# Gated cross-attention followed by a gated, fake-quantised LoRA feed-forward layer

A Trainium2 kernel in raw Bass, and a series of changes to it. Each change is traced through the code, then its result is given.

Keys and values of every batch are projected first and parked in `k_scr` and `v_scr`; an attention pipeline then runs `B * G` units of `HG` heads each. In a unit, the `KT` steps let the tensor engine issue score chunks for later units (`chunks_ahead`), the next step's scores (`sweep2`) and the product with the values (`multiply_v`), while scalar takes exponentials, vector reduces maxima and normalises, and Pool splits maxima and spreads values. Units `G - 2` and `G - 1` of the last batch also run `prepare`, which fake-quantises the feed-forward weights, folds in the LoRA terms and starts the feed-forward layer. A tail then runs the rest of it, ending in `finish` and `store_out`. Each engine follows its own program order, and only semaphore counts order one engine against another.

## The inputs

The reference program's inputs, by name, type and shape:

~~~text
x: float32 [8, 256, 128]
ctx_1024: float32 [8, 1601, 128]
mask_SxS2_fk0: float32 [256, 1601]
g_xattn: float32 [1]
g_ffn: float32 [1]
L0_xattn_Wq: float32 [128, 128]
L0_xattn_bq: float32 [128]
L0_xattn_Wk: float32 [128, 128]
L0_xattn_bk: float32 [128]
L0_xattn_Wv: float32 [128, 128]
L0_xattn_bv: float32 [128]
L0_xattn_Wo: float32 [128, 128]
L0_xattn_bo: float32 [128]
L0_ffn_W_fc: float32 [512, 128]
L0_ffn_b_fc: float32 [512]
L0_ffn_A_fc: float32 [16, 128]
L0_ffn_B_fc: float32 [512, 16]
L0_ffn_W_proj: float32 [128, 512]
L0_ffn_b_proj: float32 [128]
L0_ffn_A_proj: float32 [16, 512]
L0_ffn_B_proj: float32 [128, 16]
~~~

## The kernel

This version passes the check below. Parts that the changes do not touch are left out, as marked.

~~~python
import concourse.bass as bass
from concourse import mybir
from contextlib import ExitStack
def flamingo_block(nc, io):
    fp32, bf16, i32 = mybir.dt.float32, mybir.dt.bfloat16, mybir.dt.int32
    ALU = mybir.AluOpType
    ACT = mybir.ActivationFunctionType
    AX = mybir.AxisListType
    B, S, D = io["x"].shape
    KEYS = io["ctx_1024"].shape[1]
    F = io["L0_ffn_W_fc"].shape[0]
    RANK = io["L0_ffn_A_fc"].shape[0]
    P = 128
    NH, HD = 16, D // 16
    HG = 4
    G = NH // HG
    QT = S // P
    KT = -(-KEYS // P)
    TAIL = KEYS - (KT - 1) * P
    BANK = 512
    HALF = (KEYS + 1) // 2
    PARTS = 3
    K_PART = [0, 1, 2, 0, 1, 0]
    Q_PART = [0, 0, 0, 1, 1, 2]
    TERMS = len(K_PART)
    TR = TERMS * HD
    XR = 2 * PARTS
    KR = XR + TR
    FC = F // P
    TOK = B * S
    QSCALE = float(HD) ** -0.5
    BIG = 3.0e38
    PLAIN_TOP = 1024.0
    EPS = 1e-5
    QMAX = 127.0
    MAGIC = 1.5 * 2.0 ** 23
    CHUNKS = 2 * QT * HG
    LEAD = 5
    O_STEP, OT_STEP, Y_STEP = 2, 5, 7
    LN_STEPS = (0, 2, 4, 6, 8, 12)
    PREPARE = 9
    MX_STEP = 10
    def key_rows(t):
        return P if t < KT - 1 else TAIL
    def settled(eng, sem_, value):
        eng.wait_ge(sem_, value)
        eng.sem_inc(passed, 1)
    def cuts(width):
        return [(a, min(a + BANK, width)) for a in range(0, width, BANK)]
    with ExitStack() as ctx:
        def sb(name, shape, dt):
            return ctx.enter_context(nc.sbuf_tensor(name, shape, dt))
        def sem(name):
            return ctx.enter_context(nc.semaphore(name))
        ps = ctx.enter_context(nc.psum_tensor("ps", [P, 8, BANK], fp32))
        def bank(n):
            return ps[:, n, :]
        k_op = sb("k_op", [P, G * HG * KEYS], bf16)
        q1_op = sb("q1_op", [P, G, HG, S], bf16)
        q2_op = sb("q2_op", [P, G, HG * S], bf16)
        v_in = sb("v_in", [P, KT, D], fp32)
        v_op = sb("v_op", [P, G, KT, HG, 32], fp32)
        mask_q = sb("mask_q", [P, QT, KEYS], fp32)
        maskT = sb("maskT", [P, KT, PARTS, S], bf16)
        x_all = sb("x_all", [P, QT + B * QT, D], fp32)
        x_sb = x_all[:, QT:, :]
        work = sb("work", [P, B * G * S], fp32)
        pt = sb("pt", [P, 4, HG * S], fp32)
        junk = sb("junk", [P, HALF], fp32)
        w_qkv = sb("w_qkv", [P, 3, D], fp32)
# ... lines 71 to 156 left out
        k_scr = nc.dram_tensor("k_scr", [B, NH, PARTS, HD, KEYS], bf16, kind="Internal").ap()
        q_scr = nc.dram_tensor("q_scr", [NH, TERMS, HD, B * S], bf16, kind="Internal").ap()
        v_scr = nc.dram_tensor("v_scr", [B, KT, P, D], fp32, kind="Internal").ap()
# ... lines 160 to 227 left out
        inv_ready = sem("inv_ready")
        o_norm = sem("o_norm")
        oT_ps = sem("oT_ps")
        oT_ready = sem("oT_ready")
# ... lines 232 to 245 left out
        out_ps = sem("out_ps")
        out_ready = sem("out_ready")
        out_stored = [sem(f"out_stored{p}") for p in range(2)]
        block = ctx.enter_context(nc.Block())
        TT = (KT + 3) // 4
        CH = cuts(KEYS)
        def chunks_ahead(half):
            def pos(n):
                return CHUNKS * (n + 2 * LEAD) // (2 * KT)
            return range(pos(half), pos(half + 1))
        def tiles(ap, n_):
            return ap[:, QT * n_:QT * (n_ + 1), :] if isinstance(n_, int) else ap[:, bass.ds(QT * n_, QT), :]
        FIRST = CHUNKS * 2 * LEAD // (2 * KT)
        @block.sync
        def _(sp):
# ... lines 261 to 278 left out
            def load_ctx(b, p):
                full = (KT - 1) * P
                sp.dma_start(ctx_in[:, p, 0:KT - 1, :],
                             io["ctx_1024"][b, 0:full, :].rearrange("(t p) d -> p t d", p=P)).then_inc(ctx_loaded[p], 16)
                sp.dma_start(ctx_in[0:TAIL, p, KT - 1, :], io["ctx_1024"][b, full:KEYS, :]).then_inc(ctx_loaded[p], 16)
            def store_kv(b, p):
                for a in range(PARTS):
                    sp.dma_start(k_scr[b, :, a, :, :], k_pool[:, p, a, :]).then_inc(kv_stored[p], 16)
                sp.dma_start(v_scr[b, 0:KT - 1, :, :].rearrange("t p d -> p t d"), v_out[:, p, 0:KT - 1, :]).then_inc(kv_stored[p], 16)
                sp.dma_start(v_scr[b, KT - 1, 0:TAIL, :], v_out[0:TAIL, p, KT - 1, :]).then_inc(kv_stored[p], 16)
# ... lines 289 to 291 left out
            def zero_rows(g):
                sp.dma_start(kv_k[KR:P, g, :, :], zeros_src).then_inc(zeroed[g], 16)
            zeros_src = q1_op[KR:P, :, :, :].rearrange("r g h s -> r (g h s)")[:, 0:KEYS].unsqueeze(1).to_broadcast([P - KR, HG, KEYS])
            sp.wait_ge(ext_flag, 1)
            def first_rows(g):
                sp.dma_start(kv_k[0:XR, g, :, :], extf[:, :].unsqueeze(1).to_broadcast([XR, HG, KEYS])).then_inc(ext_out[g], 16)
# ... lines 298 to 300 left out
            def leave(b, p):
                settled(sp, k_split, b + 1 + 2)
                settled(sp, v_ev, TT * (b + 1) + 2)
                store_kv(b, p)
            with sp.Fori(0, B // 2 - 1) as i:
                for p in range(2):
                    settled(sp, ctxT_ps, TT * (2 * i + p + 1))
                    load_ctx(2 * i + p + 2, p)
                    leave(2 * i + p, p)
            for p in range(2):
                leave(B - 2 + p, p)
            def load_unit(b, g):
                h0 = HG * g
                for r0, np_ in ((0, 3), (3, 2), (5, 1)):
                    sp.dma_start(kv_k[XR + HD * r0:XR + HD * (r0 + np_), g, :, :],
                                 k_scr[b, h0:h0 + HG, 0:np_, :, :].rearrange("h a d k -> (a d) h k")).then_inc(kq_loaded[g], 16)
                src = q_scr[h0:h0 + HG, :, :, bass.ds(b * S, S)].rearrange("h t d s -> (t d) h s")
                sp.dma_start(q1_op[XR:KR, g, :, :], src).then_inc(kq_loaded[g], 16)
                sp.dma_start(q2_op[XR:KR, g, :].rearrange("r (h s) -> r h s", h=HG), src).then_inc(kq_loaded[g], 16)
            def load_v(b):
                sp.dma_start(v_in[:, 0:KT - 1, :], v_scr[b, 0:KT - 1, :, :].rearrange("t p d -> p t d")).then_inc(v_loaded, 16)
                sp.dma_start(v_in[0:TAIL, KT - 1, :], v_scr[b, KT - 1, 0:TAIL, :]).then_inc(v_loaded, 16)
            sp.wait_ge(kv_stored[0], 80 * 2)
            load_unit(0, 0)
            load_unit(0, 1)
            load_v(0)
            for p in range(2):
                sp.wait_ge(kv_stored[p], 80 * (B // 2 + 1))
            for g in range(2, G):
                zero_rows(g)
                first_rows(g)
                load_unit(0, g)
            sp.dma_start(wf_in.rearrange("p (c d) -> p c d", c=FC), io["L0_ffn_W_fc"].rearrange("(c p) d -> p c d", p=P)).then_inc(weights_loaded, 16)
            sp.dma_start(wp_in, io["L0_ffn_W_proj"]).then_inc(weights_loaded, 16)
            sp.dma_start(a_pj, io["L0_ffn_A_proj"]).then_inc(weights_loaded, 16)
            with sp.Fori(1, B) as i:
                for g in range(G):
                    if g == 2:
                        settled(sp, v_op_ready, G * i)
                        load_v(i)
                    settled(sp, o_done, G * i + g + 1)
                    load_unit(i, g)
            def store_out(b, p):
                sp.dma_start(io["out"][b].rearrange("(t p) d -> p t d", p=P), out_sb[:, p, :, :]).then_inc(out_stored[p], 16)
            with sp.Fori(0, B // 2) as i:
                for p in range(2):
                    settled(sp, out_ready, 2 * i + p + 1 + 1)
                    store_out(2 * i + p, p)
            for p in range(2):
                sp.wait_ge(out_stored[p], 16 * (B // 2 + 1))
        @block.gpsimd
        def _(pool):
            n = [0]
            def link(ins):
                n[0] += 1
                ins.then_inc(pool_chain, 1)
                pool.wait_ge(pool_chain, n[0])
            nc.gpsimd.memset(half_neg[:, :], -0.5)
            link(nc.gpsimd.memset(ident[:, :], 0.0))
            link(nc.gpsimd.affine_select(out=ident[:, :], in_=ident[:, :], compare_op=ALU.not_equal, fill=1.0,
                                         base=0, pattern=[[-1, P]], channel_multiplier=1))
            nc.gpsimd.tensor_copy(identb[:, :], ident[:, :]).then_inc(consts, 1)
            link(nc.gpsimd.memset(ones_m[:, :], 0.0))
            nc.gpsimd.memset(ones_m[0:PARTS, :], 1.0).then_inc(consts, 1)
            nc.gpsimd.memset(ones_f[:, :], 1.0).then_inc(consts, 1)
            nc.gpsimd.memset(ext[:, :], 1.0).then_inc(consts, 1)
            nc.gpsimd.memset(q1_op[:, :, :, :], 0.0).then_inc(consts, 1)
            link(nc.gpsimd.memset(q2_op[:, :, :], 0.0))
            nc.gpsimd.memset(q2_op[0:XR, :, :], 1.0).then_inc(consts, 1)
            pool.wait_ge(ln_ready, 1)
            link(nc.gpsimd.tensor_scalar(ln_var[:, :], ln_var[:, :], 1.0 / D, EPS, ALU.mult, ALU.add))
            nc.gpsimd.tensor_tensor(ln_rstd[:, :], ln_var[:, :], half_neg[:, :], ALU.pow).then_inc(rstd_ready, 1)
            for t0, t1 in ((0, KT - 1), (KT - 1, KT)):
                rows = P if t0 == 0 else TAIL
                full = mT_full[0:rows, t0 * S:t1 * S].rearrange("p (t s) -> p t s", s=S)
                res = mT_res[0:rows, t0 * S:t1 * S].rearrange("p (t s) -> p t s", s=S)
                if t0 == 0:
# ... lines 378 to 389 left out
                                    ALU.add).then_inc(bo_ready, 1)
            for p in range(2):
                pool.wait_ge(kv_stored[p], 80 * (B // 2 + 1))
            nc.gpsimd.memset(x_all[:, 0:QT, :], 0.0).then_inc(work_set, 1)
            nc.gpsimd.memset(work[:, 0:2 * S + QT * D], 1.0).then_inc(work_set, 1)
            link(nc.gpsimd.memset(v_op[:, :, :, :, :], 0.0))
            nc.gpsimd.memset(v_op[:, :, :, :, HD:HD + 1], 1.0).then_inc(v_op_set, 1)
            pool.wait_ge(v_op_set, 1)
            def spread_v(b, g):
                src = v_in[:, :, HD * HG * g:HD * HG * (g + 1)].rearrange("p t (h d) -> p t h d", h=HG)
                nc.gpsimd.tensor_copy(v_op[:, g, 0:KT - 1, :, 0:HD], src[:, 0:KT - 1])
                nc.gpsimd.tensor_copy(v_op[0:TAIL, g, KT - 1, :, 0:HD], src[0:TAIL, KT - 1]).then_inc(v_op_ready, 1)
            def split_max(u, par):
                settled(pool, mx_ready, u + 1)
                nc.gpsimd.tensor_copy(mx_bf[:, par, :, 0], mx_neg[:, par, :]).then_inc(mx_split, 1)
                pool.wait_ge(mx_split, 4 * u + 1)
                nc.gpsimd.tensor_tensor(mx_res[:, par, :], mx_neg[:, par, :], mx_bf[:, par, :, 0], ALU.subtract).then_inc(mx_split, 1)
                settled(pool, mx_split, 4 * u + 2)
                nc.gpsimd.tensor_copy(mx_bf[:, par, :, 1], mx_res[:, par, :]).then_inc(mx_split, 1)
                pool.wait_ge(mx_split, 4 * u + 3)
                nc.gpsimd.tensor_tensor(mx_bf[:, par, :, 2], mx_res[:, par, :], mx_bf[:, par, :, 1], ALU.subtract).then_inc(mx_split, 1)
            def rstd(n_):
                settled(pool, var2, n_ + 1)
                nc.gpsimd.tensor_scalar(l_var[:, :], l_sum[:, :], 1.0 / D, EPS, ALU.mult, ALU.add).then_inc(rstd2, 1)
                pool.wait_ge(rstd2, 2 * n_ + 1)
                nc.gpsimd.tensor_tensor(l_rstd[:, :], l_var[:, :], half_neg[:, 0:QT], ALU.pow).then_inc(rstd2, 1)
                xm = tiles(x_all, n_)
                nc.gpsimd.tensor_tensor(xm, xm, b_pj[:, :].unsqueeze(1).to_broadcast([P, QT, D]), ALU.add).then_inc(x_out, 1)
            def unit(i, g, last):
                u = G * i + g
                if g == 1:
                    rstd(i)
                if last and g == G - 1:
                    return
                nxt = G * i + g + 1
                split_max(nxt, (g + 1) % 2)
                if g == G - 1:
                    pool.wait_ge(v_loaded, 32 * (i + 2))
                settled(pool, o_done, nxt + 1)
                spread_v(i + (g + 1) // G, (g + 1) % G)
            split_max(0, 0)
            pool.wait_ge(v_loaded, 32)
            spread_v(0, 0)
            with pool.Fori(0, B - 1) as i:
                for g in range(G):
                    unit(i, g, False)
            for g in range(G):
                unit(B - 1, g, True)
            rstd(B)
        @block.scalar
        def _(act):
            act.dma_start(gates[:, 0:1], io["g_xattn"].rearrange("(a d) -> a d", a=1).to_broadcast([P, 1])).then_inc(ffn_loaded, 16)
            act.dma_start(gates[:, 1:2], io["g_ffn"].rearrange("(a d) -> a d", a=1).to_broadcast([P, 1])).then_inc(ffn_loaded, 16)
            act.dma_start(a_fc[:, :], io["L0_ffn_A_fc"]).then_inc(ffn_loaded, 16)
            act.dma_start(bl_fc[:, :, :], io["L0_ffn_B_fc"].rearrange("(c p) r -> p c r", p=P)).then_inc(ffn_loaded, 16)
            act.dma_start(bl_pj[:, :], io["L0_ffn_B_proj"]).then_inc(ffn_loaded, 16)
            act.dma_start(b_fc[:, :], io["L0_ffn_b_fc"].rearrange("(c p) -> p c", p=P),
                          allow_slow_non_contiguous=True).then_inc(ffn_loaded, 16)
            act.dma_start(b_pj[:, :], io["L0_ffn_b_proj"].rearrange("(a d) -> a d", a=1).to_broadcast([P, D])).then_inc(ffn_loaded, 16)
            act.wait_ge(ffn_loaded, 112)
            act.activation(tgates[:, :], gates[:, :], ACT.Tanh).then_inc(tanh_ready, 1)
# ... lines 451 to 471 left out
                    def take_ctx(c):
                        m = TT * b + c
                        lo, hi = CH[c]
                        act.wait_ge(v_ps, m + 1)
                        act.wait_ge(ctxT_ps, m + 1)
                        act.activation(ctxT[:, p, lo:hi], bank(c % 2)[:, 0:hi - lo], ACT.Copy).then_inc(ctxT_sb, 1)
                    def take_k(c):
                        m = TT * b + c
                        lo, hi = CH[c]
                        act.wait_ge(k_ps, m + 1)
                        act.activation(k_full[:, p, lo:hi], bank(2 + c % 2)[:, 0:hi - lo], ACT.Identity, bias=b_qk[:, 1:2])
                        act.activation(k_pool[:, p, 0, lo:hi], bank(2 + c % 2)[:, 0:hi - lo], ACT.Identity, bias=b_qk[:, 1:2]).then_inc(k_ev, 1)
# ... lines 484 to 490 left out
            def take_max(u, g):
                act.wait_ge(mxT_ps, u + 1)
                act.activation(q2_op[0:PARTS, g, :], bank(6 + g % 2)[:, :].bitcast(bf16)[0:PARTS, :], ACT.Copy).then_inc(mxT_sb, 1)
            def unit(i, g, last):
                for t in range(KT):
                    step = KT * (G * i + g) + t
                    r = key_rows(t)
                    slot = (KT * g + t) % 4
                    for h in range(2):
                        if h == 0:
                            act.wait_ge(pv_done, step + 1)
                        act.wait_ge(s2_ready, 2 * step + h + 1)
                        act.activation(pt[0:r, slot, h * BANK:(h + 1) * BANK], bank(4 + h)[0:r, :], ACT.Exp).then_inc(exp_done, 1)
                    if t == MX_STEP + 1 and not (last and g == G - 1):
                        take_max(G * i + g + 1, (g + 1) % G)
            take_max(0, 0)
            with act.Fori(0, B - 1) as i:
                for g in range(G):
                    unit(i, g, False)
            for g in range(G):
                unit(B - 1, g, True)
            act.wait_ge(pv_done, KT * G * B + 4)
            with act.Fori(0, B // 2) as i:
                for p in range(2):
                    for c in range(FC):
                        if c % 2 == 0:
                            act.wait_ge(h_ps, FC // 2 * (2 * i + p) + c // 2 + 1)
                        act.activation(hT[:, p, c, :], bank(2 * p + c // 2)[:, (c % 2) * S:(c % 2 + 1) * S], ACT.Gelu,
                                       bias=b_fc[:, c:c + 1]).then_inc(h_sb, 1)
        @block.vector
        def _(dve):
            n = [0]
            def link(ins):
                n[0] += 1
                ins.then_inc(dve_chain, 1)
                dve.wait_ge(dve_chain, n[0])
            for s_, d_ in ((ctxT_sb, 2), (k_ev, 2), (v_ps, 8), (v_ev, 2), (k_split, 2), (pv_done, 4), (o_done, 4),
                           (kv_stored[0], 80), (kv_stored[1], 80), (out_stored[0], 16), (out_stored[1], 16),
                           (o_norm, 1), (out_ready, 1)):
                dve.sem_inc(s_, d_)
            def bc(ap):
                return ap.unsqueeze(2).to_broadcast([P, B * QT, D])
            dve.wait_ge(x_loaded, 16)
            link(nc.vector.reduce_sum(ln_sum[:, :], x_sb[:, :, :], AX.X))
            link(nc.vector.tensor_scalar(ln_mean[:, :], ln_sum[:, :], 1.0 / D, None, ALU.mult))
            link(nc.vector.tensor_tensor(qc[:, :, :], x_sb[:, :, :], bc(ln_mean[:, :]), ALU.subtract))
            link(nc.vector.tensor_tensor(qsq[:, :, :], qc[:, :, :], qc[:, :, :], ALU.mult))
            nc.vector.reduce_sum(ln_var[:, :], qsq[:, :, :], AX.X).then_inc(ln_ready, 1)
            dve.wait_ge(mask_loaded, 32)
            link(nc.vector.tensor_scalar(mask0[:, :], mask0[:, :], -BIG, BIG, ALU.max, ALU.min))
            nc.vector.tensor_scalar(mask_q[:, :, :], mask_q[:, :, :], -BIG, BIG, ALU.max, ALU.min).then_inc(clamp, 1)
            dve.wait_ge(rstd_ready, 1)
            nc.vector.tensor_tensor(qn[:, :, :], qc[:, :, :], bc(ln_rstd[:, :]), ALU.mult).then_inc(xn_ready, 1)
            link(nc.vector.tensor_copy(m0_hi[0:1, 0:KEYS], mask0[0:1, :]))
            link(nc.vector.tensor_tensor(m0_res[0:1, :], mask0[0:1, :], m0_hi[0:1, 0:KEYS], ALU.subtract))
            link(nc.vector.tensor_copy(m0_hi[0:1, KEYS:2 * KEYS], m0_res[0:1, :]))
            nc.vector.tensor_tensor(m0_hi[0:1, 2 * KEYS:3 * KEYS], m0_res[0:1, :], m0_hi[0:1, KEYS:2 * KEYS], ALU.subtract).then_inc(m0_split, 1)
            dve.wait_ge(clamp, 1)
            flat = qsq[:, :, :].rearrange("p t d -> p (t d)")
            for t in range(QT):
                link(nc.vector.tensor_tensor(flat[:, 0:KEYS], mask_q[:, t, :], mask0[:, :], ALU.not_equal))
                link(nc.vector.tensor_reduce(rng[:, t:t + 1], flat[:, 0:KEYS], AX.X, ALU.max))
            link(nc.vector.reduce_max(rng[:, 2:3], mask0[:, :], AX.X))
            link(nc.vector.tensor_scalar(rng[:, 3:4], rng[:, 2:3], PLAIN_TOP, None, ALU.is_gt))
            link(nc.vector.tensor_scalar(rng[:, 2:3], rng[:, 2:3], -PLAIN_TOP, None, ALU.is_lt))
            nc.vector.tensor_reduce(stat_m[:, :], rng[:, :], AX.X, ALU.max).then_inc(flag_part, 1)
            dve.wait_ge(flag_ps, 1)
            nc.vector.reduce_max(flag_t[:, :], bank(5)[0:1, 0:P], AX.X).then_inc(flag_row, 1)
            dve.wait_ge(flag_row, 1)
# ... lines 560 to 593 left out
            def chunk(i, g, c):
# ... lines 595 to 599 left out
                two = ps[:, 2 * half:2 * half + 2, :].rearrange("p a n -> p (a n)")
                settled(dve, s1_ready, pos + 1)
                nc.vector.tensor_tensor_reduce(out=two[:, 0:width], in0=two[:, 0:width],
                                               in1=mask_q[:, qh % QT, lo:lo + width], scale=1.0, scalar=-3.4e38,
# ... lines 604 to 609 left out
            def normalise(u, slot):
                turned = bank(6 + slot % 2)[:, S:2 * S].rearrange("p (t j r) -> p t j r", t=QT, j=HG)
                dve.wait_ge(o_norm, u + 1)
                settled(dve, o_turned, u + 1)
                nc.vector.reciprocal(o_inv[:, :, :], turned[:, :, :, HD]).then_inc(inv_ready, 1)
                dve.wait_ge(inv_ready, u + 1)
                nc.vector.tensor_tensor(o_q[:, :, HG * HD * slot:HG * HD * (slot + 1)].rearrange("p t (j d) -> p t j d", j=HG),
                                        turned[:, :, :, 0:HD], o_inv[:, :, :].unsqueeze(3).to_broadcast([P, QT, HG, HD]),
                                        ALU.mult).then_inc(o_norm, 1)
            def take_oT(n_):
                dve.wait_ge(oT_ps, n_ + 1)
                nc.vector.tensor_copy(oT, bank(7)[:, 0:S]).then_inc(oT_ready, 1)
            def take_y(n_):
                dve.wait_ge(y_ps, n_ + 1)
                nc.vector.scalar_tensor_tensor(out=tiles(x_all, n_), in0=bank(7)[:, S:S + QT * D].rearrange("p (t d) -> p t d", t=QT),
                                               scalar=tgates[:, 0:1], in1=tiles(x_all, n_),
                                               op0=ALU.mult, op1=ALU.add).then_inc(mid_ready, 1)
            def norm_step(n_, k):
                xm = tiles(x_all, n_)
                if k == 0:
                    settled(dve, mid_ready, n_ + 1)
                    nc.vector.reduce_sum(l_mean[:, :], xm, AX.X).then_inc(ln2, 1)
                elif k == 1:
                    dve.wait_ge(ln2, 4 * n_ + 1)
                    nc.vector.tensor_scalar(l_mean[:, :], l_mean[:, :], 1.0 / D, None, ALU.mult).then_inc(ln2, 1)
                elif k == 2:
                    dve.wait_ge(ln2, 4 * n_ + 2)
                    nc.vector.tensor_tensor(x_c, xm, l_mean[:, :].unsqueeze(2).to_broadcast([P, QT, D]), ALU.subtract).then_inc(ln2, 1)
                elif k == 3:
                    dve.wait_ge(ln2, 4 * n_ + 3)
                    nc.vector.tensor_tensor(x_q, x_c, x_c, ALU.mult).then_inc(ln2, 1)
                elif k == 4:
                    dve.wait_ge(ln2, 4 * n_ + 4)
                    nc.vector.reduce_sum(l_sum[:, :], x_q, AX.X).then_inc(var2, 1)
                else:
                    dve.wait_ge(rstd2, 2 * n_ + 2)
                    nc.vector.tensor_tensor(tiles(x_n, n_), x_c, l_rstd[:, :].unsqueeze(2).to_broadcast([P, QT, D]),
                                            ALU.mult).then_inc(xn2_ready, 1)
            def stage(b, p=None):
                p = b % 2 if p is None else p
                settled(dve, xn2_ready, b + 2)
                nc.vector.tensor_copy(x_nS[:, p, :, :], tiles(x_n, b + 1)).then_inc(stage_ready, 1)
            def take_x(b, p=None):
                p = b % 2 if p is None else p
                dve.wait_ge(xT2_ps, b + 1)
                nc.vector.tensor_copy(x_nT[:, p, :], bank(6)[:, 0:S]).then_inc(xT2_sb, 1)
            def finish(b, p=None, i=0):
                p = b % 2 if p is None else p
                i = b // 2 if isinstance(b, int) else i
                dve.wait_ge(out_stored[p], 16 * (i + 1))
                dve.wait_ge(x_out, b + 2)
                dve.wait_ge(out_ps, b + 1)
                nc.vector.scalar_tensor_tensor(out=out_sb[:, p, :, :], in0=bank(4 + p)[:, 0:QT * D].rearrange("p (t d) -> p t d", t=QT),
                                               scalar=tgates[:, 1:2], in1=tiles(x_all, b + 1),
                                               op0=ALU.mult, op1=ALU.add).then_inc(out_ready, 1)
            def quantise(k, w, r_):
                link(nc.vector.tensor_scalar(wf_a, w, inv_s[:, 2 + k:3 + k], MAGIC, ALU.mult, ALU.add))
                link(nc.vector.tensor_scalar(wf_b, wf_a, -MAGIC, -QMAX - 1.0, ALU.add, ALU.max))
                link(nc.vector.tensor_scalar(wf_a, wf_b, QMAX, inv_s[:, k:k + 1], ALU.min, ALU.mult))
                link(nc.vector.tensor_tensor(wf_b, wf_a, w, ALU.subtract))
                nc.vector.tensor_tensor(r_, wf_b, w, ALU.add).then_inc(wq_ready, 1)
                dve.wait_ge(wq_ready, 1 + k)
            def prepare(t):
                if t == PREPARE:
                    dve.wait_ge(weights_loaded, 48)
                    link(nc.vector.tensor_reduce(stat[:, 0:1], wf_in, AX.X, ALU.max, apply_absolute_value=True))
                    nc.vector.tensor_reduce(stat[:, 1:2], wp_in, AX.X, ALU.max, apply_absolute_value=True).then_inc(stat_ready, 1)
                    dve.wait_ge(lora_ps, 1)
                    nc.vector.tensor_scalar(blT_fc, bank(0)[0:RANK, :], 2.0, None, ALU.mult).then_inc(lora_sb, 1)
                    dve.wait_ge(lora_ps, 2)
                    nc.vector.tensor_scalar(blT_pj[:, :], bank(1)[0:RANK, 0:D], 2.0, None, ALU.mult).then_inc(lora_sb, 1)
                    dve.wait_ge(stat_ps, 1)
                    link(nc.vector.reduce_max(stat_t[:, :], bank(2)[0:2, 0:P], AX.X))
                    nc.vector.tensor_scalar(stat_d[:, :], ident[0:2, 0:2], stat_t[:, 0:1], None, ALU.mult).then_inc(stat_diag, 1)
                if t == PREPARE + 3:
                    dve.wait_ge(stat_ps, 2)
                    link(nc.vector.tensor_copy(allstat[:, :], bank(2)[:, 0:2]))
                    link(nc.vector.tensor_scalar(inv_s[:, 0:2], allstat[:, :], 1.0 / QMAX, None, ALU.mult))
                    link(nc.vector.reciprocal(inv_s[:, 2:4], inv_s[:, 0:2]))
                    quantise(0, wf_in, wf_r)
                    quantise(1, wp_in, wp_r)
                    stage(0)
                    stage(1)
                if t == 2 * KT - 4:
                    dve.wait_ge(weff_ps, 1)
                    nc.vector.tensor_copy(w_fcT[:, :], bank(0)).then_inc(weff_sb, 1)
                    dve.wait_ge(weff_ps, 2)
                    nc.vector.tensor_copy(w_pjT[:, :, :].rearrange("p c d -> p (c d)"), bank(1)).then_inc(weff_sb, 1)
                    take_x(0)
                    stage(2)
                    take_x(1)
            def unit(i, g, last):
                u = G * i + g
                for t in range(KT):
                    for c in [*chunks_ahead(2 * t), *chunks_ahead(2 * t + 1)]:
                        ahead = g + 1 + c // CHUNKS
                        if not (last and ahead >= G):
                            chunk(i, ahead, c % CHUNKS)
                    if t == O_STEP + 1:
                        normalise(u, (g - 1) % G)
                    if g == 0 and t == OT_STEP + 1:
                        take_oT(i)
                    if g == 0 and t == Y_STEP + 1:
                        take_y(i)
                    if g == 1 and t in LN_STEPS:
                        norm_step(i, LN_STEPS.index(t))
                    if last and g >= G - 2:
                        prepare(KT * (g - G + 2) + t)
                dve.wait_ge(pv_done, KT * (u + 1) + 4)
                nc.vector.tensor_copy(o_raw[:, g % 2, :], bank(6 + g % 2)[:, 0:S]).then_inc(o_done, 1)
            for c in range(CHUNKS):
                chunk(0, 0, c)
            for c in range(FIRST):
                chunk(0, 1, c)
            with dve.Fori(0, B - 1) as i:
                for g in range(G):
                    unit(i, g, False)
            for g in range(G):
                unit(B - 1, g, True)
            normalise(B * G, G - 1)
            take_oT(B)
            take_x(2)
            take_y(B)
            for k in range(5):
                norm_step(B, k)
            stage(3)
            finish(0)
            norm_step(B, 5)
            with dve.Fori(0, B // 2 - 2) as i:
                for k in (1, 2):
                    b = 2 * i + k
                    take_x(b + 2, k % 2)
                    stage(b + 3, 1 - k % 2)
                    finish(b, k % 2, i + k // 2)
            take_x(B - 1)
            for b in (B - 3, B - 2, B - 1):
                finish(b)
        @block.tensor
        def _(pe):
# ... lines 749 to 777 left out
                    def turn(c):
                        pe.wait_ge(ctxT_sb, TT * b + c + 1)
                        for t in range(4 * c, min(4 * c + 4, KT)):
                            r = key_rows(t)
                            m = nc.tensor.transpose(bank(c % 2)[:, (t % 4) * P:(t % 4) * P + r], ctx_in[0:r, p, t, :], ident[0:r, 0:r])
                        m.then_inc(ctxT_ps, 1)
# ... lines 784 to 803 left out
            def chunk(i, g, c):
# ... lines 805 to 811 left out
                if c == 0:
                    pe.wait_ge(kq_loaded[slot], 80 * (i + g // G + 1))
                    pe.wait_ge(ext_out[slot], 16)
                    pe.wait_ge(zeroed[slot], 16)
                if not (isinstance(i, int) and pos < 2):
                    pe.wait_ge(s1_done, pos - 1)
                for k, (a, z) in enumerate(cuts(width)):
# ... lines 819 to 821 left out
            def turn_max(u, slot, batch):
                pe.wait_ge(mx_split, 4 * (u + 1))
                pe.wait_ge(o_norm, u + 1)
                if slot == 1:
                    pe.wait_ge(mid_ready, batch + 1)
                rows = bank(6 + slot % 2)[:, :].bitcast(bf16)
                for j in range(HG * QT):
                    m = nc.tensor.transpose(rows[0:PARTS, j * P:(j + 1) * P], mx_bf[:, slot % 2, j, :], identb[:, :])
                m.then_inc(mxT_ps, 1)
            def sweep2(i, g, t, arm):
# ... lines 832 to 836 left out
                for k in range(2):
                    if not (isinstance(i, int) and step == 0):
                        pe.wait_ge(exp_done, 2 * step + k - 1)
                    out = bank(4 + k)[0:r, :]
# ... lines 841 to 853 left out
            def multiply_v(i, g, t):
                step = KT * (G * i + g) + t
                r = key_rows(t)
                if t == 0:
                    pe.wait_ge(v_op_ready, G * i + g + 1)
                pe.wait_ge(exp_done, 2 * step + 2)
                for h in range(HG):
                    m = nc.tensor.matmul(bank(6 + g % 2)[32 * h:32 * h + 32, 0:S], v_op[0:r, g, t, h, :],
                                         pt[0:r, (KT * g + t) % 4, h * S:(h + 1) * S],
                                         start=(t == 0), stop=(t == KT - 1))
                m.then_inc(pv_done, 1)
            def turn_o(u, par):
                pe.wait_ge(o_done, u + 4)
                for t in range(QT):
                    m = nc.tensor.transpose(bank(6 + par)[:, S + t * P:S + (t + 1) * P], o_raw[:, par, t * P:(t + 1) * P], ident[:, :])
                m.then_inc(o_turned, 1)
            def turn_back(n_):
                pe.wait_ge(o_norm, G * n_ + 1 + 1)
                for t in range(QT):
                    m = nc.tensor.transpose(bank(7)[:, t * P:(t + 1) * P], o_q[:, t, :], ident[:, :])
                m.then_inc(oT_ps, 1)
            def project_o(n_):
                pe.wait_ge(oT_ready, n_ + 1)
                for t in range(QT):
                    m = nc.tensor.matmul(bank(7)[:, S + t * D:S + (t + 1) * D], oT[:, t * P:(t + 1) * P], w_o[:, :],
                                         start=True, stop=True)
                m.then_inc(y_ps, 1)
            def turn_x(b, p=None):
                p = b % 2 if p is None else p
                pe.wait_ge(stage_ready, b + 1)
                if not (isinstance(b, int) and b == 0):
                    pe.wait_ge(xT2_sb, b)
                for t in range(QT):
                    m = nc.tensor.transpose(bank(6)[:, t * P:(t + 1) * P], x_nS[:, p, t, :], ident[:, :])
                m.then_inc(xT2_ps, 1)
            def widen(b, p=None):
                p = b % 2 if p is None else p
                pe.wait_ge(xT2_sb, b + 1)
                for c in range(FC):
                    m = nc.tensor.matmul(bank(2 * p + c // 2)[:, (c % 2) * S:(c % 2 + 1) * S], w_fcT[:, c * P:(c + 1) * P],
                                         x_nT[:, p, :], start=True, stop=True)
                    if c % 2:
                        m.then_inc(h_ps, 1)
            def narrow(b, p=None):
                p = b % 2 if p is None else p
                if not (isinstance(b, int) and b == 0):
                    pe.wait_ge(out_ready, b)
                for t in range(QT):
                    for c in range(FC):
                        if t == 0:
                            pe.wait_ge(h_sb, FC * b + c + 1)
                        m = nc.tensor.matmul(bank(4 + p)[:, t * D:(t + 1) * D], hT[:, p, c, t * P:(t + 1) * P], w_pjT[:, c, :],
                                             start=(c == 0), stop=(c == FC - 1))
                m.then_inc(out_ps, 1)
            def prepare(t):
                if t == PREPARE + 1:
                    pe.wait_ge(s1_done, CHUNKS * G * B)
                    pe.wait_ge(ffn_loaded, 112)
                    for c in range(FC):
                        m = nc.tensor.transpose(bank(0)[0:RANK, c * P:(c + 1) * P], bl_fc[:, c, :], ident[:, :])
                    m.then_inc(lora_ps, 1)
                    nc.tensor.transpose(bank(1)[0:RANK, 0:P], bl_pj[:, :], ident[:, :]).then_inc(lora_ps, 1)
                    pe.wait_ge(stat_ready, 1)
                    nc.tensor.transpose(bank(2)[0:2, 0:P], stat[:, :], ident[:, :]).then_inc(stat_ps, 1)
                if t == PREPARE + 3:
                    pe.wait_ge(stat_diag, 1)
                    nc.tensor.matmul(bank(2)[:, 0:2], ones_f[0:2, :], stat_d[:, :], start=True, stop=True).then_inc(stat_ps, 1)
                if t == KT + 6:
                    pe.wait_ge(lora_sb, 2)
                    pe.wait_ge(wq_ready, 1)
                    for c in range(FC):
                        cs = slice(c * P, (c + 1) * P)
                        nc.tensor.matmul(bank(0)[:, cs], wf_r[:, cs], ident[:, :], start=True, stop=False)
                        m = nc.tensor.matmul(bank(0)[:, cs], a_fc[:, :], blT_fc[:, cs], start=False, stop=True)
                    m.then_inc(weff_ps, 1)
                if t == KT + 7:
                    pe.wait_ge(wq_ready, 2)
                    for c in range(FC):
                        cs = slice(c * P, (c + 1) * P)
                        nc.tensor.matmul(bank(1)[:, cs], wp_r[:, cs], ident[:, :], start=True, stop=False)
                        m = nc.tensor.matmul(bank(1)[:, cs], a_pj[:, cs], blT_pj[:, :], start=False, stop=True)
                    m.then_inc(weff_ps, 1)
                if t == KT + 9:
                    pe.wait_ge(o_norm, G * B + 1)
                    turn_x(0)
                if t == KT + 11:
                    turn_x(1)
                if t == KT + 12:
                    pe.wait_ge(weff_sb, 2)
                    widen(0)
            def unit(i, g, last, arm):
                final = last and g == G - 1
                def ahead(half):
                    for c in chunks_ahead(half):
                        unit_ = g + 1 + c // CHUNKS
                        if not (last and unit_ >= G):
                            chunk(i, unit_, c % CHUNKS)
                for t in range(KT):
                    ahead(2 * t)
                    if t + 1 < KT:
                        sweep2(i, g, t + 1, arm)
                    elif not final:
                        sweep2(i, g + 1, 0, arm)
                    if t == O_STEP:
                        turn_o(G * i + g, (g - 1) % 2)
                    if g == 0 and t == OT_STEP:
                        turn_back(i)
                    if g == 0 and t == Y_STEP:
                        project_o(i)
                    if t == MX_STEP and not final:
                        turn_max(G * i + g + 1, (g + 1) % G, i)
                    ahead(2 * t + 1)
                    if last and g >= G - 2:
                        prepare(KT * (g - G + 2) + t)
                    multiply_v(i, g, t)
            def either(body):
                with pe.If(general != 0):
                    body("general")
                with pe.Else():
                    body("plain")
# ... lines 974 to 1002 left out
_INS = ['x', 'ctx_1024', 'mask_SxS2_fk0', 'g_xattn', 'g_ffn', 'L0_xattn_Wq', 'L0_xattn_bq', 'L0_xattn_Wk', 'L0_xattn_bk',
        'L0_xattn_Wv', 'L0_xattn_bv', 'L0_xattn_Wo', 'L0_xattn_bo', 'L0_ffn_W_fc', 'L0_ffn_b_fc', 'L0_ffn_A_fc',
        'L0_ffn_B_fc', 'L0_ffn_W_proj', 'L0_ffn_b_proj', 'L0_ffn_A_proj', 'L0_ffn_B_proj']
def kernel(**inputs):
# ... lines 1007 to 1012 left out
    for name in _INS:
        a = _np.ascontiguousarray(inputs[name])
        arrays[f"in_{name}"] = a
        io[name] = nc.dram_tensor(f"in_{name}", a.shape, _mybir.dt.from_np(a.dtype), kind="ExternalInput").ap()
    shape = arrays["in_x"].shape
    io["out"] = nc.dram_tensor("out_0", shape, _mybir.dt.float32, kind="ExternalOutput").ap()
# ... lines 1019 to 1022 left out
~~~

## The check

Each version is built for the chip and then run in the instruction-level simulator with its race detector on. The run must end, and the outputs must be finite and agree with the reference within bounds. A version can fail by a data race (a PSUM bank conflict among them), a semaphore race, a deadlock, NaN or inf, wrong values, a read of memory that it has not written, or a refusal by the build. The simulator fills memory that was never written with NaN and refuses most reads of bytes that still belong to an earlier tile.

## Change 1, to the kernel above

~~~diff
--- before.py
+++ after.py
@@ -681,7 +681,7 @@
                     dve.wait_ge(stat_ps, 1)
                     link(nc.vector.reduce_max(stat_t[:, :], bank(2)[0:2, 0:P], AX.X))
                     nc.vector.tensor_scalar(stat_d[:, :], ident[0:2, 0:2], stat_t[:, 0:1], None, ALU.mult).then_inc(stat_diag, 1)
-                if t == PREPARE + 3:
+                if t == O_STEP + 2:
                     dve.wait_ge(stat_ps, 2)
                     link(nc.vector.tensor_copy(allstat[:, :], bank(2)[:, 0:2]))
                     link(nc.vector.tensor_scalar(inv_s[:, 0:2], allstat[:, :], 1.0 / QMAX, None, ALU.mult))
@@ -690,7 +690,6 @@
                     quantise(1, wp_in, wp_r)
                     stage(0)
                     stage(1)
-                if t == 2 * KT - 4:
                     dve.wait_ge(weff_ps, 1)
                     nc.vector.tensor_copy(w_fcT[:, :], bank(0)).then_inc(weff_sb, 1)
                     dve.wait_ge(weff_ps, 2)
~~~

The vector engine's `stat_ps` block in `prepare`, with `quantise` and the first `stage` calls, moves from step `PREPARE + 3` to `O_STEP + 2` and absorbs the block that ran at `2 * KT - 4`. Two things are to be checked: whether `stat_ps` can reach 2 before vector passes that step, and whether `weff_ps` and `xT2_ps` can reach their awaited values without any later vector instruction.

`prepare` receives `KT * (g - G + 2) + t`, which is plain t in unit `G - 2` of the last batch. `PREPARE` is 9 and `O_STEP + 2` is 4. The tensor engine raises `stat_ps` at step 10, behind `pe.wait_ge(stat_ready, 1)`, and at step 12, behind `pe.wait_ge(stat_diag, 1)`. Vector raises `stat_ready` and `stat_diag` in its own block at step 9. It now meets `dve.wait_ge(stat_ps, 2)` at step 4, five steps ahead of both. Vector waits for `stat_ps`, `stat_ps` waits for `stat_ready`, and `stat_ready` stands behind vector's wait, so the count stays at 0.

The first `weff_ps` increment is at tensor step `KT + 6`, in unit `G - 1`, after that unit's `turn_o` at t = 2. `pe.wait_ge(o_done, u + 4)` with 4 given at the start needs u closed units, including unit `G - 2`, which vector has not left. `xT2_ps`, first raised at `KT + 9`, is later still. This is a second circle; the `stat_ps` wait precedes it on vector's queue and stops the kernel first.

Verdict: it deadlocks.

Result: the version deadlocked.

~~~text
DeadlockException: Deadlock detected!
simulate(): machine quiescent with 54 timeline(s) still parked — deadlock:
  core 0 I-1655: parked on SemWait { wait: SyncWait { sync_type: semaphore, id: 171, ant_name: Some("s2_ready"), wait_mode: sem_ge_imm, wait_value: Some(797), wait_reg: None }, receive_overhead_ns: 8 }
  core 0 I-1657: parked on DeviceAcquire { device: Engine { engine: Activation, component: WAIT_STAGE }, role: OTHER, parts: DeviceParts { mask: 65535, mode: 0 } }
  core 0 I-1659: parked on DeviceAcquire { device: Engine { engine: Activation, component: WAIT_STAGE }, role: OTHER, parts: DeviceParts { mask: 65535, mode: 0 } }
  core 0 I-2605: parked on SemWait { wait: SyncWait { sync_type: semaphore, id: 138, ant_name: Some("stat_ps"), wait_mode: sem_ge_imm, wait_value: Some(2), wait_reg: None }, receive_overhead_ns: 7 }
[cut]
~~~

## Change 2, to the kernel above

~~~diff
--- before.py
+++ after.py
@@ -37,7 +37,7 @@
     CHUNKS = 2 * QT * HG
     LEAD = 5
     O_STEP, OT_STEP, Y_STEP = 2, 5, 7
-    LN_STEPS = (0, 2, 4, 6, 8, 12)
+    LN_STEPS = ((1, 0), (1, 9), (1, 10), (1, 11), (2, 0), (2, 10))
     PREPARE = 9
     MX_STEP = 10
     def key_rows(t):
@@ -417,7 +417,7 @@
                 nc.gpsimd.tensor_tensor(xm, xm, b_pj[:, :].unsqueeze(1).to_broadcast([P, QT, D]), ALU.add).then_inc(x_out, 1)
             def unit(i, g, last):
                 u = G * i + g
-                if g == 1:
+                if g == 2:
                     rstd(i)
                 if last and g == G - 1:
                     return
@@ -674,6 +674,7 @@
                     dve.wait_ge(weights_loaded, 48)
                     link(nc.vector.tensor_reduce(stat[:, 0:1], wf_in, AX.X, ALU.max, apply_absolute_value=True))
                     nc.vector.tensor_reduce(stat[:, 1:2], wp_in, AX.X, ALU.max, apply_absolute_value=True).then_inc(stat_ready, 1)
+                if t == PREPARE + 1:
                     dve.wait_ge(lora_ps, 1)
                     nc.vector.tensor_scalar(blT_fc, bank(0)[0:RANK, :], 2.0, None, ALU.mult).then_inc(lora_sb, 1)
                     dve.wait_ge(lora_ps, 2)
@@ -681,12 +682,13 @@
                     dve.wait_ge(stat_ps, 1)
                     link(nc.vector.reduce_max(stat_t[:, :], bank(2)[0:2, 0:P], AX.X))
                     nc.vector.tensor_scalar(stat_d[:, :], ident[0:2, 0:2], stat_t[:, 0:1], None, ALU.mult).then_inc(stat_diag, 1)
-                if t == PREPARE + 3:
+                if t == PREPARE + 2:
                     dve.wait_ge(stat_ps, 2)
                     link(nc.vector.tensor_copy(allstat[:, :], bank(2)[:, 0:2]))
                     link(nc.vector.tensor_scalar(inv_s[:, 0:2], allstat[:, :], 1.0 / QMAX, None, ALU.mult))
                     link(nc.vector.reciprocal(inv_s[:, 2:4], inv_s[:, 0:2]))
                     quantise(0, wf_in, wf_r)
+                if t == KT + O_STEP + 2:
                     quantise(1, wp_in, wp_r)
                     stage(0)
                     stage(1)
@@ -711,8 +713,8 @@
                         take_oT(i)
                     if g == 0 and t == Y_STEP + 1:
                         take_y(i)
-                    if g == 1 and t in LN_STEPS:
-                        norm_step(i, LN_STEPS.index(t))
+                    if (g, t) in LN_STEPS:
+                        norm_step(i, LN_STEPS.index((g, t)))
                     if last and g >= G - 2:
                         prepare(KT * (g - G + 2) + t)
                 dve.wait_ge(pv_done, KT * (u + 1) + 4)
@@ -915,10 +917,10 @@
                     nc.tensor.transpose(bank(1)[0:RANK, 0:P], bl_pj[:, :], ident[:, :]).then_inc(lora_ps, 1)
                     pe.wait_ge(stat_ready, 1)
                     nc.tensor.transpose(bank(2)[0:2, 0:P], stat[:, :], ident[:, :]).then_inc(stat_ps, 1)
-                if t == PREPARE + 3:
+                if t == PREPARE + 2:
                     pe.wait_ge(stat_diag, 1)
                     nc.tensor.matmul(bank(2)[:, 0:2], ones_f[0:2, :], stat_d[:, :], start=True, stop=True).then_inc(stat_ps, 1)
-                if t == KT + 6:
+                if t == KT + 3:
                     pe.wait_ge(lora_sb, 2)
                     pe.wait_ge(wq_ready, 1)
                     for c in range(FC):
@@ -926,7 +928,7 @@
                         nc.tensor.matmul(bank(0)[:, cs], wf_r[:, cs], ident[:, :], start=True, stop=False)
                         m = nc.tensor.matmul(bank(0)[:, cs], a_fc[:, :], blT_fc[:, cs], start=False, stop=True)
                     m.then_inc(weff_ps, 1)
-                if t == KT + 7:
+                if t == KT + 8:
                     pe.wait_ge(wq_ready, 2)
                     for c in range(FC):
                         cs = slice(c * P, (c + 1) * P)
~~~

The change spreads `norm_step` over units 1 and 2, moves `rstd` to unit 2, and splits and re-times the `prepare` blocks on the vector and tensor engines. Two things are to be checked: whether `var2` and `rstd2` are raised without a circular wait while `x_c` stays intact, and whether every `lora_ps`, `stat_diag`, `wq_ready` and `weff_ps` wait in `prepare` has a reachable producer.

Step k == 0 at (1, 0) needs `mid_ready`, raised by `take_y(i)` in unit 0. Steps 0 to 3 raise `ln2` four times, and step 4 at (2, 0) awaits `4 * n_ + 4`, so `var2` rises from vector's own work. Pool meets `rstd(i)` first in unit 2, before `split_max`, and brings `rstd2` to `2 * n_ + 2`; vector asks at (2, 10). The next printed write of `x_c` is the next batch's k == 2, behind its wait for `ln2` at `4 * n_ + 2`; the next batch's k == 1 raises that count and is issued after that read on vector's queue, which the Trainium skill's PSUM page calls strict FIFO, so the wait covers the read.

Tensor step 10 raises `lora_ps` to 2 before awaiting `stat_ready`, which vector gave at step 9. Vector step 10 then raises `lora_sb` to 2 and `stat_diag`; tensor step 11 brings `stat_ps` to 2; vector step 11 makes `wq_ready` 1.

Tensor can now finish that unit, so vector passes its `pv_done` wait. Tensor step `KT + 3` finds its counts. Vector step `KT + 4` makes `wq_ready` 2 for tensor step `KT + 8`. No tensor wait up to there uses a count raised at vector step `2 * KT - 4`, where `weff_ps` 2 is awaited.

Verdict: it passes the check.

Result: the version passed the check.

## Change 3, on top of change 2

~~~diff
--- before.py
+++ after.py
@@ -917,10 +917,10 @@
                     nc.tensor.transpose(bank(1)[0:RANK, 0:P], bl_pj[:, :], ident[:, :]).then_inc(lora_ps, 1)
                     pe.wait_ge(stat_ready, 1)
                     nc.tensor.transpose(bank(2)[0:2, 0:P], stat[:, :], ident[:, :]).then_inc(stat_ps, 1)
-                if t == PREPARE + 2:
+                if t == O_STEP + 1:
                     pe.wait_ge(stat_diag, 1)
                     nc.tensor.matmul(bank(2)[:, 0:2], ones_f[0:2, :], stat_d[:, :], start=True, stop=True).then_inc(stat_ps, 1)
-                if t == KT + 3:
+                if t == KT - 4:
                     pe.wait_ge(lora_sb, 2)
                     pe.wait_ge(wq_ready, 1)
                     for c in range(FC):
@@ -928,7 +928,7 @@
                         nc.tensor.matmul(bank(0)[:, cs], wf_r[:, cs], ident[:, :], start=True, stop=False)
                         m = nc.tensor.matmul(bank(0)[:, cs], a_fc[:, :], blT_fc[:, cs], start=False, stop=True)
                     m.then_inc(weff_ps, 1)
-                if t == KT + 8:
+                if t == KT - 3:
                     pe.wait_ge(wq_ready, 2)
                     for c in range(FC):
                         cs = slice(c * P, (c + 1) * P)
~~~

In the tensor engine's `prepare`, the `stat_d` matmul moves to step `O_STEP + 1`, and the two weight groups that raise `weff_ps` move to `KT - 4` and `KT - 3`. Two things are to be checked: whether `stat_diag` can be raised before the tensor engine passes its new wait, and whether `wq_ready` can reach 2 without tensor work that is issued after step `KT - 3`.

In unit `G - 2` of the last batch `prepare` receives plain t; `O_STEP + 1` is 3 and `PREPARE + 1` is 10. Vector raises `stat_diag` in its step-10 block, after waiting for `lora_ps` 1, `lora_ps` 2 and `stat_ps` 1. Tensor raises those three counts in its own step-10 block. Tensor now stops at `pe.wait_ge(stat_diag, 1)` at step 3, seven steps before that block. `stat_diag` needs `lora_ps`, and `lora_ps` stands behind the wait for `stat_diag`. Vector does not even get to step 10: its `chunk` awaits `s1_ready`, and `chunks_ahead` spreads the last unit's chunks to half `2 * KT - 11`, while tensor at step 3 has issued halves 0 to 7 only.

`quantise(1, wp_in, wp_r)` runs at vector step `KT + O_STEP + 2`, one unit later. To leave unit `G - 2`, vector needs `pv_done` at `KT * (u + 1) + 4`; 4 are initial, so every `multiply_v` of the unit must finish. `prepare` precedes `multiply_v`, so waiting for `wq_ready` 2 at `KT - 3` blocks the last three. That second circle lies later on tensor's queue, so step 3 deadlocks first.

Verdict: it deadlocks.

Result: the version deadlocked.

~~~text
DeadlockException: Deadlock detected!
simulate(): machine quiescent with 42 timeline(s) still parked — deadlock:
  core 0 I-1640: parked on SemWait { wait: SyncWait { sync_type: semaphore, id: 171, ant_name: Some("s2_ready"), wait_mode: sem_ge_imm, wait_value: Some(791), wait_reg: None }, receive_overhead_ns: 8 }
  core 0 I-1642: parked on DeviceAcquire { device: Engine { engine: Activation, component: WAIT_STAGE }, role: OTHER, parts: DeviceParts { mask: 65535, mode: 0 } }
  core 0 I-1644: parked on DeviceAcquire { device: Engine { engine: Activation, component: WAIT_STAGE }, role: OTHER, parts: DeviceParts { mask: 65535, mode: 0 } }
  core 0 I-2600: parked on SemWait { wait: SyncWait { sync_type: semaphore, id: 165, ant_name: Some("s1_ready"), wait_mode: sem_ge_imm, wait_value: Some(508), wait_reg: None }, receive_overhead_ns: 11 }
[cut]
~~~

## Change 4, to the kernel above

~~~diff
--- before.py
+++ after.py
@@ -906,7 +906,7 @@
                                              start=(c == 0), stop=(c == FC - 1))
                 m.then_inc(out_ps, 1)
             def prepare(t):
-                if t == PREPARE + 1:
+                if t == 0:
                     pe.wait_ge(s1_done, CHUNKS * G * B)
                     pe.wait_ge(ffn_loaded, 112)
                     for c in range(FC):
@@ -915,10 +915,10 @@
                     nc.tensor.transpose(bank(1)[0:RANK, 0:P], bl_pj[:, :], ident[:, :]).then_inc(lora_ps, 1)
                     pe.wait_ge(stat_ready, 1)
                     nc.tensor.transpose(bank(2)[0:2, 0:P], stat[:, :], ident[:, :]).then_inc(stat_ps, 1)
-                if t == PREPARE + 3:
+                if t == O_STEP + 1:
                     pe.wait_ge(stat_diag, 1)
                     nc.tensor.matmul(bank(2)[:, 0:2], ones_f[0:2, :], stat_d[:, :], start=True, stop=True).then_inc(stat_ps, 1)
-                if t == KT + 6:
+                if t == KT - 4:
                     pe.wait_ge(lora_sb, 2)
                     pe.wait_ge(wq_ready, 1)
                     for c in range(FC):
~~~

In the tensor engine's `prepare`, the `lora_ps` transposes move to step 0, the `stat_d` matmul to `O_STEP + 1`, and the first weight group to `KT - 4`. Two things are to be checked: whether `s1_done` can reach `CHUNKS * G * B` with only the chunks issued by step 0, and whether `stat_ready` can be raised without tensor work that follows its wait.

In unit `G - 2` of the last batch, tensor step 0 runs `ahead(0)` and `ahead(1)` before `prepare(0)`. The last unit's chunks issued by then are those below `CHUNKS * 12 // (2 * KT)`. `LN_STEPS` holds 12, so `KT` is at least 13 and this is fewer than half of `CHUNKS`. The total `CHUNKS * G * B` counts every chunk of every unit. Vector's `chunk` waits in `settled(dve, s1_ready, pos + 1)`, so vector finishes only chunks that tensor has issued. The rest sit in tensor's later `ahead` calls, up to half `2 * KT - 11`, all behind `pe.wait_ge(s1_done, CHUNKS * G * B)`. Tensor waits for vector's chunks, and vector waits for tensor's.

`stat_ready` is raised by vector at step `PREPARE`, 9. On the way there, steps 1 and later run chunks whose `s1_ready` counts also come from tensor work after step 0. So `pe.wait_ge(stat_ready, 1)` at step 0 would close a second circle. It stands below the `s1_done` wait in the same block, so `s1_done` is where tensor stops, and the kernel deadlocks.

Verdict: it deadlocks.

Result: the version deadlocked.

~~~text
DeadlockException: Deadlock detected!
simulate(): machine quiescent with 7 timeline(s) still parked — deadlock:
  Core 0: DVE waits for PE, PE waits for DVE.
  The program has branches, so an instruction said to be still to come may never run.
  Core 0: DVE is stuck at I-2584 (EventSemaphore, just before kernel.py:602): s1_ready (Sem165) is 503 and must be >= 504. PE I-8075 (Matmult, kernel.py:819) would add 1, but comes 13 instructions after I-8059, where PE is stuck; 8 more instructions would add to it.
  Core 0: PE is stuck at I-8059 (EventSemaphore, just before kernel.py:913): s1_done (Sem166) is 503 and must be >= 512. DVE I-8975 (ISA, kernel.py:602) would add 1, but comes 2 instructions after I-2584, where DVE is stuck; 8 more instructions would add to it.
[cut]
~~~
